# A change to a kernel

A Trainium2 kernel in raw Bass. Each change is traced through the code before it is run; then its result is given, and at the end why.

## The inputs

From the reference program:

~~~python
kernel_name = 'mk_seq_preln_d1_jaxref_r8_515cb0'
~~~

The reference program's inputs, by name, type and shape:

~~~text
L0_attn_x: float32 [8, 512, 256]
L0_attn_Wq: float32 [256, 256]
L0_attn_bq: float32 [256]
L0_attn_Wk: float32 [64, 256]
L0_attn_bk: float32 [64]
L0_attn_Wv: float32 [64, 256]
L0_attn_bv: float32 [64]
L0_attn_Wo: float32 [256, 256]
L0_attn_bo: float32 [256]
L0_ffn_gate_w: float32 [64, 256]
L0_ffn_gu_w: float32 [64, 128, 256]
L0_ffn_dp_w: float32 [64, 256, 64]
L0_ffn_sh_gate_w: float32 [64, 256]
L0_ffn_sh_up_w: float32 [64, 256]
L0_ffn_sh_down_w: float32 [256, 64]
L0_ffn_sh_gate1_w: float32 [1, 256]
~~~

## The kernel

This version passes the check below. Parts that the changes do not touch are left out, as marked.

~~~python
from contextlib import ExitStack
import numpy as np
import concourse.bass as bass
from concourse import mybir
F32 = mybir.dt.float32
F32R = mybir.dt.float32r
BF16 = mybir.dt.bfloat16
I32 = mybir.dt.int32
U32 = mybir.dt.uint32
ALU = mybir.AluOpType
ACT = mybir.ActivationFunctionType
AX = mybir.AxisListType
P = 128
BATCH, SEQ, D = 8, 512, 256
HEADS, KV_HEADS, HEAD_D = 16, 4, 16
KV_D = KV_HEADS * HEAD_D
QK_D = D + KV_D
QKV_D = D + 2 * KV_D
PAIRS_OF_HEADS = HEADS // 2
TILES = SEQ // P
TOKENS = BATCH * SEQ
ALL_TILES = TOKENS // P
KC = D // P
EXPERTS, INNER, TOP = 64, 64, 8
GU = 2 * INNER
# ... lines 26 to 33 stand in the diff
C_IDENT, C_MASK1, C_MASK2, C_TRI, C_PIDX = 0, P, 2 * P, 3 * P, 4 * P
C_COS = 5 * P
C_SIN = C_COS + TILES * 8
C_NSIN = C_SIN + TILES * 8
C_BQKV = C_NSIN + TILES * 8
C_BO = C_BQKV + QKV_D
C_BLK = C_BO + D
C_DSTC = C_BLK + BLOCKS
C_DIGIT = C_DSTC + ALL_TILES * TOP
C_END = C_DIGIT + 4
def held(value):
    return max(value, 0) if isinstance(value, int) else value
def build(nc, x, const, wqkv, wo, wroute, wgu, wdp, wshd, out):
    rows_d = nc.dram_tensor("rows_d", (BLOCKS * P, ROW), F32, kind="Internal").ap()
    res_d = nc.dram_tensor("res_d", (ROUTED, D), F32, kind="Internal").ap()
    x2_d = nc.dram_tensor("x2_d", (TOKENS, D + SHARED), F32, kind="Internal").ap()
    x_v = x.rearrange("b (t p) h -> (b t) p h", p=P)
    x2_v = x2_d.rearrange("(t p) h -> t p h", p=P)
    with ExitStack() as top:
        sem = lambda n: top.enter_context(nc.semaphore(n))
        ksb = lambda n, s, d: top.enter_context(nc.sbuf_tensor(n, s, d))
# ... lines 55 to 60 stand in the diff
        waits_met = sem("waits_met")
        with ExitStack() as ctx:
            sb = lambda n, s, d: ctx.enter_context(nc.sbuf_tensor(n, s, d))
            ps = lambda n, s: ctx.enter_context(nc.psum_tensor(n, s, F32))
            two = lambda n, s, d: [sb(f"{n}{k}", s, d) for k in range(2)]
            taken_up = [0]
            def room(*shape):
                at = taken_up[0]
                taken_up[0] += int(np.prod(shape))
# ... lines 70 to 85 left out
            ks = sb("ks", [P, KV_HEADS, 2, 4, 32], F32R)
# ... lines 87 to 96 left out
            blank = sb("blank", [P, ROW], F32)
# ... lines 98 to 112 left out
            pay = two("pay", [P, TILES, ROW], F32)
# ... lines 114 to 117 left out
            etop = sb("etop", [P, TILES, TOP], F32)
# ... lines 119 to 154 left out
            def blanks_for(b):
                blocks = (b + 1) * SEQ * TOP // P + EXPERTS - 1
                return min(BLANKS, -(-blocks // PIECE))
            UNIT = 5
            SLOTS = PAIRS_OF_HEADS * UNIT
# ... lines 160 to 163 left out
            def banks(h, par, t):
                first = isinstance(h, int) and h * 2 + par == 0
# ... lines 166 to 205 left out
            block = ctx.enter_context(nc.Block())
            @block.sync
            def _(sp):
                for t in range(TILES):
                    sp.dma_start(xin[:, t, :], x_v[t]).then_inc(s_x[t], 16)
                sp.dma_start(cst[:], const).then_inc(s_const, 16)
                sp.dma_start(wqkv_s[:], wqkv).then_inc(s_const, 16)
                sp.dma_start(wo_s[:], wo).then_inc(s_late, 16)
                sp.dma_start(wroute_s[:], wroute).then_inc(s_late, 16)
                sp.dma_start(shd_w[0:INNER, :], wshd).then_inc(s_late, 16)
                def pre(h, par, t, k):
                    tile = (h * 2 + par) * TILES + t
                    if k == -PRE_AT and not (isinstance(h, int) and h * 2 + par == 0):
                        sp.wait_ge(s_xn, held(tile - TILES + 1))
                        sp.dma_start(xin[:, t, :], x_v[bass.ds(tile, 1)].rearrange("a p h -> p (a h)")
                                     ).then_inc(s_x[t], 16)
                def post(h, par, t, k):
                    tile = (h * 2 + par) * TILES + t
                    if k == 0:
                        sp.wait_ge(s_xb, held(tile - 1))
                        sp.dma_start(xr[t % 2][:], x_v[bass.ds(tile, 1)].rearrange("a p h -> p (a h)")
                                     ).then_inc(s_xr[t % 2], 16)
                    if k == 7:
                        sp.wait_ge(s_x2, tile + 1)
                        sp.wait_ge(s_pre, tile + 1)
                        sp.dma_start(x2_v[bass.ds(tile, 1)].rearrange("a p h -> p (a h)"), x2[t % 2][:]
                                     ).then_inc(s_x2out[t % 2], 16)
                program(sp, {"pre": pre, "post": post})
                sp.wait_ge(s_x2out[0], 16 * ALL_TILES // 2)
                sp.wait_ge(s_x2out[1], 16 * ALL_TILES // 2)
# ... lines 236 to 243 stand in the diff
                pool.memset(taken[:], 0.0)
                pool.memset(ks[:].bitcast(F32), 0.0)
                for k in range(2):
                    pool.memset(v1[k][:], 0.0)
                    pool.memset(qs[k][:].bitcast(F32), 0.0)
# ... lines 249 to 253 left out
                for ab in range(2):
                    pool.memset(ks[:, :, ab, 3, ab:ab + 1].bitcast(F32), 1.0)
                    last = pool.memset(ks[:, :, ab, 3, ab + 2:ab + 3].bitcast(F32), 1.0)
                last.then_inc(s_memset, 1)
                pool.wait_ge(s_const, 32)
                def pre(h, par, t, k):
                    tile, u = (h * 2 + par) * TILES + t, t % 2
                    if k == 0:
                        pool.wait_ge(s_ln1, tile + 1)
                        pool.sem_inc(waits_met)
                        pool.tensor_scalar(rstd[u][:], mv[u][:, 1:2], EPS, None, ALU.add).then_inc(s_var1, 1)
# ... lines 265 to 274 left out
                def post(h, par, t, k):
# ... lines 276 to 280 left out
                    if k == 2:
                        pool.wait_ge(s_ln2, tile + 1)
                        pool.sem_inc(waits_met)
                        pool.tensor_scalar(rstd2[u][:], mv2[u][:, 1:2], EPS, None, ALU.add).then_inc(s_var2, 1)
                        pool.wait_ge(s_var2, tile + 1)
                        pool.tensor_tensor(rstd2[u][:], rstd2[u][:], minus_half[:], ALU.pow).then_inc(s_rstd2, 1)
                def route(h, par, k):
                    b = h * 2 + par
                    c = lambda k, n=1: col[:, k:k + n]
                    def chained(ins, step):
                        ins.then_inc(s_pool, 1)
                        pool.wait_ge(s_pool, b * STEPS + step)
                        pool.sem_inc(waits_met)
                    STEPS = 12
                    if k == 0:
# ... lines 296 to 299 left out
                        pool.tensor_copy(pay[par][:, :, C_DST:C_DST + TOP],
                                         cst[:, bass.ds(C_DSTC + b * (TILES * TOP), TILES * TOP)]
                                         .rearrange("p (t k) -> p t k", k=TOP))
                    if k == 2:
                        pool.wait_ge(s_cnt, b + 1)
                        pool.sem_inc(waits_met)
                        chained(pool.tensor_scalar(c(5), c(4), P / 2 - 0.5, 1.0 / P, ALU.add, ALU.mult), 1)
                        chained(pool.tensor_scalar(c(5), c(5), 2.0 ** 23, None, ALU.add), 2)
                        chained(pool.tensor_scalar(c(6), c(5), -(2.0 ** 23), float(P), ALU.add, ALU.mult), 3)
                        pool.tensor_tensor(c(7), c(6), c(1), ALU.subtract).then_inc(s_new, 1)
                        chained(pool.tensor_scalar(c(12), c(0), c(2), 1.0, ALU.add, ALU.add), 4)
# ... lines 311 to 317 stand in the diff
                        chained(pool.tensor_tensor(c(10), c(8), c(1), ALU.subtract), 6)
                        chained(pool.tensor_tensor(c(14), c(10), c(2), ALU.subtract), 7)
                        pool.tensor_tensor(diag[:], cst[0:EXPERTS, C_IDENT:C_IDENT + EXPERTS].unsqueeze(1)
                                           .to_broadcast([EXPERTS, 3, EXPERTS]),
                                           c(12, 3).unsqueeze(2).to_broadcast([EXPERTS, 3, EXPERTS]),
                                           ALU.mult).then_inc(s_diag, 1)
                        chained(pool.tensor_tensor(c(9), c(8), c(7), ALU.add), 8)
                        chained(pool.tensor_scalar(c(11), c(7), 0.0, c(14), ALU.is_gt, ALU.mult), 9)
                        chained(pool.tensor_tensor(c(2), c(2), c(11), ALU.add), 10)
                        chained(pool.tensor_copy(c(0), c(4)), 11)
                        chained(pool.tensor_copy(c(1), c(6)), 12)
                    if k == 11:
                        pool.wait_ge(s_slot, b + 1)
                        pool.sem_inc(waits_met)
                        pool.tensor_scalar(slot_i[par][:], slot_f[:], -1.0, None, ALU.add).then_inc(s_sloti, 1)
                def scatter(h, par, n):
                    b = h * 2 + par
                    if n == 0:
                        pool.wait_ge(s_sloti, b + 1)
                        pool.wait_ge(s_rw, b + 1)
                        pool.sem_inc(waits_met)
                        for piece in range(blanks_for(b) if isinstance(b, int) else BLANKS):
                            pool.wait_ge(s_blank[piece], 16)
                    t, k = divmod(n, TOP)
                    pool.indirect_dma_start(
                        rows_d, bass.IndirectOffsetOnAxis(ap=slot_i[par][:, t, k:k + 1], axis=0),
                        pay[par][:, t, :], None).then_inc(s_scat[par], 16)
# ... lines 345 to 348 left out
            def _(pe):
# ... lines 350 to 352 left out
                def pre(h, par, t, k):
                    tile, u = (h * 2 + par) * TILES + t, t % 2
                    psp, ago = banks(h, par, t)
                    if k == 2:
                        pe.wait_ge(s_xn, tile + 1)
                        pe.wait_ge(s_split, held(4 * (tile - ago + 1) - 1))
                        for c in range(KC):
                            last = pe.transpose(psp[:, 0, c * P:(c + 1) * P], xn[u][:, c * P:(c + 1) * P], ident)
                        last.then_inc(s_xnT_ps, 1)
                    if k == 3:
                        pe.wait_ge(s_xnT, tile + 1)
                        pe.wait_ge(s_split, held(4 * (tile - ago + 1)))
                        for c in range(KC):
                            last = pe.matmul(psp[:, 1, 0:QKV_D], xnT[u][:, c, :], wqkv_s[:, c, :],
                                             start=(c == 0), stop=(c == KC - 1))
                        last.then_inc(s_qkv_ps, 1)
                    if k in (9, 10):
# ... lines 370 to 374 left out
                        for half in range(2):
                            if k == 10:
                                pe.wait_ge(s_split, 4 * tile + half + 1)
                            for n in range(4):
                                last = pe.transpose(psp[:, half, n * P:(n + 1) * P].bitcast(F32R),
# ... lines 380 to 409 left out
                def max_up(h, par, p, beside):
# ... lines 411 to 414 left out
                    for i in range(TILES):
                        last = pe.transpose(ps1[:, 0, i * P:(i + 1) * P].bitcast(F32R), mt[p % 2][:, i, :], ident_r[:])
# ... lines 417 to 449 left out
                def pv(h, par, g, kt):
# ... lines 451 to 455 left out
                    for hh in range(4):
# ... lines 457 to 460 left out
                        last = pe.matmul(psv[32 * hh:32 * hh + 32, kt * P:SEQ], v1[par][:, kt, g, :], rhs,
# ... lines 462 to 464 left out
                def post(h, par, t, k):
                    b = h * 2 + par
                    tile, u = b * TILES + t, t % 2
                    if k == 0:
# ... lines 469 to 474 left out
                        for g in range(KV_HEADS):
                            last = pe.transpose(psq[:, g * P:(g + 1) * P], oT[par][:, g, t * P:(t + 1) * P], ident)
                        last.then_inc(s_o_ps, 1)
                    if k == 1:
                        pe.wait_ge(s_y, tile + 1)
                        for c in range(KC):
                            last = pe.transpose(psq[:, c * P:(c + 1) * P], yb[u][:, c * P:(c + 1) * P], ident)
                        last.then_inc(s_yT_ps, 1)
                    if k == 2:
                        pe.wait_ge(s_yT, tile + 1)
                        for c in range(KC):
                            last = pe.matmul(psq[:, 0:D], yT[u][:, c, :], wo_s[:, c, :],
                                             start=(c == 0), stop=(c == KC - 1))
                        last.then_inc(s_att_ps, 1)
                    if k == 5:
                        pe.wait_ge(s_x2n, tile + 1)
                        for c in range(KC):
                            last = pe.transpose(psq[:, c * P:(c + 1) * P], pay[par][:, t, c * P:(c + 1) * P], ident)
# ... lines 493 to 627 left out
            def _(dve):
# ... lines 629 to 636 left out
                def pre(h, par, t, k):
                    tile, u = (h * 2 + par) * TILES + t, t % 2
                    psp, _ = banks(h, par, t)
# ... lines 640 to 667 left out
                    if k == 8:
# ... lines 669 to 673 left out
                        for ab in range(2):
                            c = slice(16 * ab, 16 * ab + 16)
                            last = dve.tensor_tensor(ks[:, :, ab, 1, c], kf, ks[:, :, ab, 0, c], ALU.subtract)
# ... lines 677 to 743 left out
                def route(h, par, k):
# ... lines 745 to 754 left out
                    if k == 4:
# ... lines 756 to 758 left out
                        dve.tensor_tensor(col[:, 3:4], psq[0:EXPERTS, 1:2], col[:, 3:4], ALU.add).then_inc(s_base, 1)
# ... lines 760 to 767 left out
                    if k == 9:
# ... lines 769 to 773 left out
                        dve.tensor_tensor(place[:], place[:], wide(1), ALU.mult).then_inc(s_pl, 1)
                        dve.wait_ge(s_pl, 4 * b + 2)
                        dve.tensor_tensor(place[:], rank, place[:], ALU.add).then_inc(s_pl, 1)
                        dve.wait_ge(s_pl, 4 * b + 3)
                        dve.tensor_tensor(place[:], place[:], chosen[:], ALU.mult).then_inc(s_pl, 1)
                    if k == 10:
                        dve.wait_ge(s_pl, 4 * b + 4)
                        dve.sem_inc(waits_met)
                        for t in range(TILES):
                            last = dve.max(slot_f[:, t, :], place[:, t, :])
                        last.then_inc(s_slot, 1)
                program(dve, {"pre": pre, "main": main, "post": post, "route": route})
# ... lines 786 to 848 stand in the diff
                                  ALU.mult).then_inc(e_neg, 1)
                dve.wait_ge(e_own_ps, 1)
                dve.tensor_copy(owner[:], psA[:, 0, 0:BLOCKS]).then_inc(e_own, 1)
                dve.wait_ge(e_own, 1)
                dve.tensor_tensor(digits[:], owner[0:1, :].rearrange("o (w r) -> o w r", r=4),
                                  cst[0:1, C_DIGIT:C_END].unsqueeze(1).to_broadcast([1, BLOCKS // 4, 4]),
                                  ALU.mult).then_inc(e_words, 1)
                dve.wait_ge(e_words, 1)
# ... lines 857 to 920 stand in the diff
                pe.matmul(psA[:, 0, 0:BLOCKS], pidx_neg[:], taken[:], start=True, stop=True).then_inc(e_own_ps, 1)
# ... lines 922 to 1103 stand in the diff
    c[:, C_IDENT:C_IDENT + P] = np.eye(P)
    c[:, C_MASK1:C_MASK1 + P] = np.where(p[None, :] > p[:, None], MASKED, 0.0)
    c[:, C_MASK2:C_MASK2 + P] = np.where(p[:, None] > p[None, :], MASKED, 0.0)
    c[:, C_TRI:C_TRI + P] = p[:, None] < p[None, :]
    c[:, C_PIDX:C_PIDX + P] = p[:, None]
    i = np.arange(1, HEAD_D // 2 + 1, dtype=np.float32)
    thetas = np.float32(10000.0) ** (np.float32(-2.0) * (i - np.float32(1.0)) / np.float32(HEAD_D))
    ang = np.arange(1, SEQ + 1, dtype=np.float32)[:, None] * thetas.astype(np.float32)
    for at, table in ((C_COS, np.cos(ang)), (C_SIN, np.sin(ang)), (C_NSIN, -np.sin(ang))):
# ... lines 1113 to 1148 left out
~~~

## The check

Each version is built for the chip and then run in the instruction-level simulator with its race detector on. The run must end, and the outputs must be finite and agree with the reference within bounds. A version can fail by a data race, a semaphore race, a deadlock, NaN or inf, wrong values, a read of memory that it has not written, or a refusal by the build. The simulator fills memory that was never written with NaN and refuses most reads of bytes that still belong to an earlier tile.

## Change 1, to the kernel above

~~~diff
--- before.py
+++ after.py
@@ -26,8 +26,8 @@
 SHARED = 2 * INNER + 1
 ROUTED = TOKENS * TOP
 BLOCKS = ROUTED // P + EXPERTS
-ROW = D + 3 * TOP
-C_IDX, C_RW, C_DST = D, D + TOP, D + 2 * TOP
+ROW = D + 2 * TOP
+C_IDX, C_DST = D, D + TOP
 EPS = 1e-5
 MASKED = -1e30
 SKIP = 65536.0
@@ -55,6 +55,7 @@
         cst = ksb("cst", [P, C_END], F32)
         shd_w = ksb("shd_w", [P, D], F32)
         taken = ksb("taken", [EXPERTS, BLOCKS], F32)
+        rw_all = ksb("rw_all", [P, ALL_TILES * TOP], F32)
         ident = cst[:, C_IDENT:C_IDENT + P]
         wgu_s = ksb("wgu_s", [P, EXPERTS * KC * GU], F32)
         e_w = sem("weights_in")
@@ -236,8 +237,8 @@
             @block.gpsimd
             def _(pool):
                 pool.memset(blank[:, 0:C_IDX], 0.0)
-                pool.memset(blank[:, C_IDX:C_RW], -1.0)
-                pool.memset(blank[:, C_RW:ROW], 0.0)
+                pool.memset(blank[:, C_IDX:C_DST], -1.0)
+                pool.memset(blank[:, C_DST:ROW], 0.0)
                 pool.memset(ones_f[:], 1.0)
                 pool.memset(minus_half[:], -0.5)
                 pool.memset(col[:], 0.0)
@@ -311,7 +312,8 @@
                         chained(pool.tensor_scalar(c(13), c(1), c(2), 1.0, ALU.add, ALU.add), 5)
                     if k == 4:
                         pool.wait_ge(s_erec, b + 1)
-                        pool.tensor_tensor(pay[par][:, :, C_RW:C_RW + TOP], etop[:],
+                        pool.tensor_tensor(rw_all[:, bass.ds(b * (TILES * TOP), TILES * TOP)]
+                                           .rearrange("p (t k) -> p t k", k=TOP), etop[:],
                                            erec[:].to_broadcast([P, TILES, TOP]), ALU.mult).then_inc(s_rw, 1)
                     if k == 5:
                         pool.wait_ge(s_base, b + 1)
@@ -786,63 +788,87 @@
         with ExitStack() as ctx:
             sb = lambda n, s, d: ctx.enter_context(nc.sbuf_tensor(n, s, d))
             ps = lambda n, s: ctx.enter_context(nc.psum_tensor(n, s, F32))
-            wdp_s = sb("wdp_s", [P, EXPERTS * D], F32)
+            PAIRS = BLOCKS // 2
+            G, R, Y = 16, 4, 12
+            wdp_s = sb("wdp_s", [INNER, EXPERTS * D], F32)
             owner = sb("owner", [P, BLOCKS], F32)
             digits = sb("digits", [1, BLOCKS // 4, 4], F32)
             words_f = sb("words_f", [1, BLOCKS // 4], F32)
             words = sb("words", [1, BLOCKS // 4], I32)
             pidx_neg = sb("pidx_neg", [EXPERTS, P], F32)
-            G, R = 16, 4
             xg = sb("xg", [P, G, ROW], F32)
-            xT = sb("xT", [P, 2, KC, P], F32)
-            sg = sb("sg", [P, 2, INNER], F32)
-            inner = sb("inner", [P, 2, P], F32)
-            innerT = sb("innerT", [P, 2, P], F32)
-            y = sb("y", [P, G, D], F32)
+            xT = sb("xT", [P, 2, 2, KC, P], F32)
+            inner = sb("inner", [P, 2, 2, INNER], F32)
+            innerT = sb("innerT", [INNER, 2, 2, P], F32)
+            y = sb("y", [P, Y, D], F32)
             hit = sb("hit", [P, G // R, R, TOP], F32)
-            hits = sb("hits", [P, G // R, R, 2, TOP], F32)
-            picked = sb("picked", [P, G // R, R, 2], F32)
+            picked = sb("picked", [P, G // R, R], F32)
             dst_i = sb("dst_i", [P, G], I32)
+            yk = sb("yk", [P, 2, TOP, D], F32)
+            xs = sb("xs", [P, 2, D + SHARED], F32)
+            act_s = sb("act_s", [P, 2, INNER], F32)
+            half_t = sb("half_t", [P, 2, 1], F32)
+            sh = sb("sh", [P, 2, INNER], F32)
+            shT = sb("shT", [INNER, 2, P], F32)
+            acc = sb("acc", [P, 2, D], F32)
+            fin = sb("fin", [P, 2, D], F32)
             psA = ps("psA", [P, 2, SEQ])
             psB = ps("psB", [P, 2, SEQ])
-            psC = ps("psC", [P, 2, SEQ])
             psD = ps("psD", [P, 2, SEQ])
-            (e_wdp, e_zero_dve, e_zero, e_neg, e_own_ps, e_own, e_words, e_a_ps, e_a, e_b_ps, e_sg, e_in, e_c_ps, e_c, e_d_ps, e_d,
-             e_hit, e_hits, e_pick, e_dst) = [sem(n) for n in (
-                 "down_weights_in zeros_dve zeros pidx_negated owner_psum owner_ready words_ready xgT_psum xgT_ready gu_psum silu_ready "
+            psS = ps("psS", [P, SEQ])
+            psY = ps("psY", [P, SEQ])
+            (e_wdp, e_neg, e_own_ps, e_own, e_words, e_a_ps, e_a, e_b_ps, e_sg, e_in, e_c_ps, e_c, e_d_ps, e_d,
+             e_hit, e_hits, e_pick, e_dst, c_silu, c_half, c_sh, c_t_ps, c_t, c_y_ps, c_acc, c_fin) = [sem(n) for n in (
+                 "down_weights_in pidx_negated owner_psum owner_ready words_ready xgT_psum xgT_ready gu_psum silu_ready "
                  "inner_ready innerT_psum innerT_ready down_psum yrow_ready hit_ready hits_ready picked_ready "
-                 "dst_ready").split()]
+                 "dst_ready shared_silu shared_gate sh_ready shT_psum shT_ready shared_psum sum_step fin_ready").split()]
             e_x = [sem(f"xg_in{k}") for k in range(G)]
-            e_out = [sem(f"y_out{k}") for k in range(G)]
-            ROUNDS, TURN = BLOCKS // G, 3
+            e_out = [sem(f"y_out{k}") for k in range(Y)]
+            c_in = [sem(f"yk_in{k}") for k in range(2)]
+            c_out = [sem(f"fin_out{k}") for k in range(2)]
+            out_v = out.rearrange("b (t p) h -> (b t) p h", p=P)
+            rows_v = rows_d.rearrange("(j p) r -> j p r", p=P)
+            res_v = res_d.rearrange("(t p k) h -> t p (k h)", p=P, k=TOP)
+            STEPS = PAIRS + 4
+            LOADED_BEFORE, SUMMED_AFTER, SUM_STEPS = 20, 9, 4
+            def complete(tile):
+                return min(BLOCKS, (tile // TILES + 1) * SEQ * TOP // P + EXPERTS - 1)
+            def every(tile):
+                return 4 if tile // TILES == BATCH - 2 else 8
+            def load_turn(tile):
+                return complete(tile) + LOADED_BEFORE + every(tile) * (tile % TILES)
+            def sum_step(tile):
+                return (complete(tile) + every(tile) * (tile % TILES)) // 2 + SUMMED_AFTER
+            late_sums = [tile for tile in range(ALL_TILES) if sum_step(tile) + SUM_STEPS >= STEPS]
+            def tile_at(step):
+                return [(tile, step - sum_step(tile)) for tile in range(ALL_TILES)
+                        if tile not in late_sums and 0 <= step - sum_step(tile) <= SUM_STEPS]
             block = ctx.enter_context(nc.Block())
-            def rounds(eng, *stages):
-                def blocks(n, ks):
-                    for k in ks:
-                        for behind, stage in stages:
-                            back = k < behind
-                            if (isinstance(n, int) and not 0 <= n * G + k - behind < BLOCKS
-                                    and stage.__name__ != "load_offsets"):
-                                continue
-                            stage(n - 1 if back else n, (k - behind) % G)
-                blocks(0, range(G))
-                blocks(1, range(G))
-                with eng.Fori(0, (ROUNDS - 2) // TURN) as turn:
-                    for r in range(TURN):
-                        blocks(turn * TURN + (2 + r), range(G))
-                blocks(ROUNDS, range(max(behind for behind, _ in stages)))
             @block.sync
             def _(sp):
-                rows_v = rows_d.rearrange("(j p) r -> j p r", p=P)
-                def load(n, k):
-                    if isinstance(n, int) and n == 0 and k == 4:
-                        sp.dma_start(wdp_s[0:INNER, :], wdp).then_inc(e_wdp, 16)
-                    j = n * G + k
-                    sp.wait_ge(e_a_ps, held(j - G + 1))
-                    sp.wait_ge(e_in, held(j - G + 1))
-                    sp.dma_start(xg[:, k, :], rows_v[bass.ds(j, 1)].rearrange("a p r -> p (a r)")
-                                 ).then_inc(e_x[k], 16)
-                rounds(sp, (0, load))
+                def load_tile(tile):
+                    for n in range(Y):
+                        written = (complete(tile) - n + Y - 1) // Y
+                        sp.wait_ge(e_out[n], 16 * written)
+                    if tile >= 2:
+                        sp.wait_ge(c_acc, TOP * (tile - 1))
+                        sp.wait_ge(c_sh, tile - 1)
+                    sp.dma_start(yk[:, tile % 2].rearrange("p k h -> p (k h)"), res_v[tile]).then_inc(c_in[tile % 2], 16)
+                    sp.dma_start(xs[:, tile % 2], x2_v[tile]).then_inc(c_in[tile % 2], 16)
+                tile = 0
+                for j in range(BLOCKS):
+                    if j == 4:
+                        sp.dma_start(wdp_s[:], wdp).then_inc(e_wdp, 16)
+                    if j >= G:
+                        sp.wait_ge(e_a_ps, (j - G) // 2 + 1)
+                        sp.wait_ge(e_pick, (j - G) // R + 1)
+                    sp.dma_start(xg[:, j % G, :], rows_v[j]).then_inc(e_x[j % G], 16)
+                    while tile < ALL_TILES and load_turn(tile) <= j:
+                        load_tile(tile)
+                        tile += 1
+                while tile < ALL_TILES:
+                    load_tile(tile)
+                    tile += 1
             @block.vector
             def _(dve):
                 dve.tensor_scalar(pidx_neg[:], cst[0:EXPERTS, C_PIDX:C_PIDX + P], -1.0, None,
@@ -857,64 +883,149 @@
                 dve.tensor_reduce(words_f[:], digits[:], AX.X, ALU.add).then_inc(e_words, 1)
                 dve.wait_ge(e_words, 2)
                 dve.tensor_copy(words[:], words_f[:]).then_inc(e_words, 1)
-                dve.memset(wdp_s[INNER:P, EXPERTS * D // 2:EXPERTS * D], 0.0).then_inc(e_zero_dve, 1)
-                dve.wait_ge(e_zero, 1)
-                def pick(n, k):
-                    if k % R != 0:
-                        return
-                    j, m = n * G + k, k // R
-                    q = n * (G // R) + m
+                def pick(q):
+                    m, k = q % (G // R), q * R % G
                     for r in range(R):
-                        dve.wait_ge(e_x[k + r], 16 * (n + 1))
-                    own = owner[:, bass.ds(j, R)].unsqueeze(2).to_broadcast([P, R, TOP])
+                        dve.wait_ge(e_x[k + r], 16 * (q * R // G + 1))
+                    own = owner[:, q * R:q * R + R].unsqueeze(2).to_broadcast([P, R, TOP])
                     dve.tensor_tensor(hit[:, m], xg[:, k:k + R, C_IDX:C_IDX + TOP], own,
                                       ALU.is_equal).then_inc(e_hit, 1)
                     dve.wait_ge(e_hit, q + 1)
-                    dve.tensor_tensor(hits[:, m], xg[:, k:k + R, C_RW:C_RW + 2 * TOP].rearrange(
-                        "p r (a k) -> p r a k", a=2), hit[:, m].unsqueeze(2).to_broadcast([P, R, 2, TOP]),
-                        ALU.mult).then_inc(e_hits, 1)
+                    dve.tensor_tensor(hit[:, m], xg[:, k:k + R, C_DST:C_DST + TOP], hit[:, m],
+                                      ALU.mult).then_inc(e_hits, 1)
                     dve.wait_ge(e_hits, q + 1)
-                    dve.tensor_reduce(picked[:, m], hits[:, m], AX.X, ALU.add).then_inc(e_pick, 1)
-                def destine(n, k):
-                    if k % R != 0:
-                        return
-                    m = k // R
-                    dve.wait_ge(e_pick, n * (G // R) + m + 1)
-                    for r in range(R):
-                        dve.wait_ge(e_out[k + r], 16 * n)
-                    dve.tensor_scalar(dst_i[:, k:k + R], picked[:, m, :, 1], SKIP, None, ALU.add).then_inc(e_dst, 1)
-                def gated(n, k):
-                    j = n * G + k
-                    dve.wait_ge(e_sg, j + 1)
-                    dve.wait_ge(e_pick, n * (G // R) + k // R + 1)
-                    dve.wait_ge(e_c_ps, held(j - 1))
-                    dve.scalar_tensor_tensor(out=inner[:, k % 2, 0:INNER], in0=sg[:, k % 2, :],
-                                             scalar=picked[:, k // R, k % R, 0:1], in1=psB[:, k % 2, INNER:GU],
-                                             op0=ALU.mult, op1=ALU.mult).then_inc(e_in, 1)
-                def innerT_copy(n, k):
-                    j = n * G + k
-                    dve.wait_ge(e_c_ps, j + 1)
-                    dve.wait_ge(e_d_ps, held(j - 1))
-                    dve.tensor_copy(innerT[:, k % 2, :], psC[:, k % 2, 0:P]).then_inc(e_c, 1)
-                rounds(dve, (2, innerT_copy), (1, gated), (3, destine), (0, pick))
+                    dve.tensor_reduce(picked[:, m], hit[:, m], AX.X, ALU.add).then_inc(e_pick, 1)
+                def destine(q):
+                    k = q * R % G
+                    dve.wait_ge(e_pick, q + 1)
+                    if q * R >= G:
+                        for r in range(R):
+                            j = q * R + r - G
+                            dve.wait_ge(e_out[j % Y], 16 * (j // Y + 1))
+                    dve.tensor_scalar(dst_i[:, k:k + R], picked[:, q % (G // R)], SKIP, None,
+                                      ALU.add).then_inc(e_dst, 1)
+                def gated(i):
+                    dve.wait_ge(e_sg, i + 1)
+                    up = psB[:, i % 2, 0:2 * GU].rearrange("p (b u i) -> p b u i", b=2, u=2)[:, :, 1, :]
+                    dve.tensor_tensor(inner[:, i % 2], inner[:, i % 2], up, ALU.mult).then_inc(e_in, 1)
+                def innerT_copy(i):
+                    dve.wait_ge(e_c_ps, i + 1)
+                    if i >= 2:
+                        dve.wait_ge(e_d_ps, i - 1)
+                    dve.tensor_copy(innerT[:, i % 2], psB[0:INNER, i % 2, 2 * GU:2 * GU + 2 * P]
+                                    .rearrange("p (b n) -> p b n", b=2)).then_inc(e_c, 1)
+                def shared(tile):
+                    u = tile % 2
+                    dve.wait_ge(c_half, tile + 1)
+                    dve.tensor_scalar(half_t[:, u], half_t[:, u], 0.5, 0.5, ALU.mult, ALU.add).then_inc(c_silu, 1)
+                    dve.wait_ge(c_silu, 2 * tile + 2)
+                    if tile >= 2:
+                        dve.wait_ge(c_t_ps, tile - 1)
+                    dve.scalar_tensor_tensor(out=sh[:, u], in0=act_s[:, u], scalar=half_t[:, u],
+                                             in1=xs[:, u, D + INNER + 1:D + SHARED],
+                                             op0=ALU.mult, op1=ALU.mult).then_inc(c_sh, 1)
+                def add(tile, k):
+                    u = tile % 2
+                    if k == 0:
+                        dve.wait_ge(c_in[u], 32 * (tile // 2 + 1))
+                    else:
+                        dve.wait_ge(c_acc, TOP * tile + k)
+                    at = tile * TOP + k
+                    dve.scalar_tensor_tensor(out=acc[:, u], in0=yk[:, u, k], scalar=rw_all[:, at:at + 1],
+                                             in1=xs[:, u, 0:D] if k == 0 else acc[:, u],
+                                             op0=ALU.mult, op1=ALU.add).then_inc(c_acc, 1)
+                def finish(tile):
+                    u = tile % 2
+                    dve.wait_ge(c_acc, TOP * (tile + 1))
+                    dve.wait_ge(c_y_ps, tile + 1)
+                    if tile >= 2:
+                        dve.wait_ge(c_out[u], 16 * (tile // 2))
+                    dve.tensor_tensor(fin[:, u], psY[:, 0:D], acc[:, u], ALU.add).then_inc(c_fin, 1)
+                pick(0)
+                destine(0)
+                for i in range(STEPS):
+                    if 0 <= i - 1 < PAIRS:
+                        gated(i - 1)
+                    if 0 <= i - 2 < PAIRS:
+                        innerT_copy(i - 2)
+                    if i % 2 == 1 and (i + 1) * 2 < BLOCKS:
+                        pick((i + 1) // 2)
+                        destine((i + 1) // 2)
+                    for tile, s in tile_at(i):
+                        if s == 0:
+                            shared(tile)
+                        if s < SUM_STEPS:
+                            add(tile, 2 * s)
+                            add(tile, 2 * s + 1)
+                        else:
+                            finish(tile)
+                for tile in late_sums:
+                    shared(tile)
+                    for k in range(TOP):
+                        add(tile, k)
+                    finish(tile)
             @block.scalar
             def _(act):
-                def xT_copy(n, k):
-                    j = n * G + k
-                    act.wait_ge(e_a_ps, j + 1)
-                    act.wait_ge(e_b_ps, held(j - 1))
-                    act.copy(xT[:, k % 2], psA[:, k % 2, 0:D].rearrange("p (k n) -> p k n", k=KC)).then_inc(e_a, 1)
-                def silu(n, k):
-                    j = n * G + k
-                    act.wait_ge(e_b_ps, j + 1)
-                    act.wait_ge(e_in, held(j - 1))
-                    act.activation(sg[:, k % 2, :], psB[:, k % 2, 0:INNER], ACT.Silu).then_inc(e_sg, 1)
-                def y_copy(n, k):
-                    j = n * G + k
-                    act.wait_ge(e_d_ps, j + 1)
-                    act.wait_ge(e_out[k], 16 * n)
-                    act.copy(y[:, k, :], psD[:, k % 2, 0:D]).then_inc(e_d, 1)
-                rounds(act, (0, xT_copy), (1, silu), (3, y_copy))
+                def xT_copy(i):
+                    act.wait_ge(e_a_ps, i + 1)
+                    if i >= 2:
+                        act.wait_ge(e_b_ps, i - 1)
+                    act.copy(xT[:, i % 2], psA[:, i % 2, :].rearrange("p (b k n) -> p b k n", b=2, k=KC)).then_inc(e_a, 1)
+                def silu(i):
+                    act.wait_ge(e_b_ps, i + 1)
+                    if i >= 2:
+                        act.wait_ge(e_c_ps, i - 1)
+                    gate = psB[:, i % 2, 0:2 * GU].rearrange("p (b u i) -> p b u i", b=2, u=2)[:, :, 0, :]
+                    act.activation(inner[:, i % 2], gate, ACT.Silu).then_inc(e_sg, 1)
+                def y_copy(i):
+                    act.wait_ge(e_d_ps, i + 1)
+                    for j in (2 * i, 2 * i + 1):
+                        if j >= Y:
+                            act.wait_ge(e_out[j % Y], 16 * (j // Y))
+                    act.copy(y[:, 2 * i % Y:2 * i % Y + 2, :].rearrange("p b h -> p (b h)"), psD[:, i % 2, :]).then_inc(e_d, 1)
+                def shared(tile):
+                    u = tile % 2
+                    act.wait_ge(c_in[u], 32 * (tile // 2 + 1))
+                    if tile >= 2:
+                        act.wait_ge(c_sh, tile - 1)
+                    act.activation(act_s[:, u], xs[:, u, D:D + INNER], ACT.Silu).then_inc(c_silu, 1)
+                    act.activation(half_t[:, u], xs[:, u, D + INNER:D + INNER + 1], ACT.Tanh, scale=0.5).then_inc(c_half, 1)
+                def shT_copy(tile):
+                    u = tile % 2
+                    act.wait_ge(c_t_ps, tile + 1)
+                    if tile >= 2:
+                        act.wait_ge(c_y_ps, tile - 1)
+                    act.copy(shT[:, u], psS[0:INNER, 0:P]).then_inc(c_t, 1)
+                def store(tile):
+                    act.wait_ge(c_fin, tile + 1)
+                    act.dma_start(out_v[tile], fin[:, tile % 2, :]).then_inc(c_out[tile % 2], 16)
+                stored = 0
+                for i in range(STEPS):
+                    if i < PAIRS:
+                        xT_copy(i)
+                    if 0 <= i - 1 < PAIRS:
+                        silu(i - 1)
+                    if 0 <= i - 3 < PAIRS:
+                        y_copy(i - 3)
+                    for tile, s in tile_at(i):
+                        if s == 0:
+                            shared(tile)
+                        if s == 2:
+                            shT_copy(tile)
+                    while stored not in late_sums and sum_step(stored) + SUM_STEPS < i:
+                        store(stored)
+                        stored += 1
+                for tile in late_sums:
+                    shared(tile)
+                    shT_copy(tile)
+                    while stored < tile:
+                        store(stored)
+                        stored += 1
+                while stored < ALL_TILES:
+                    store(stored)
+                    stored += 1
+                for k in range(2):
+                    act.wait_ge(c_out[k], 16 * ALL_TILES // 2)
             @block.tensor
             def _(pe):
                 pe.wait_ge(e_neg, 1)
@@ -922,182 +1033,94 @@
                 pe.wait_ge(e_words, 3)
                 pe.wait_ge(e_w, 16 * 2 * TILES)
                 offsets = {}
-                def load_offsets(n, k):
-                    if k == 0:
-                        first = -1 if not isinstance(n, int) or n > 0 else 0
-                        count = (0 if isinstance(n, int) and n == ROUNDS else G // 4) - first
-                        _, values = nc.values_load_multi_w_load_instructions(
-                            words[0:1, bass.ds(n * (G // R) + first, count)], engines=(mybir.EngineType.PE,),
-                            min_val=0, max_val=EXPERTS ** 4 - 1)
-                        for w in range(count):
-                            for r in range(4):
-                                at = 6 * r - 8
-                                offsets[4 * (first + w) + r] = (
-                                    (values[w] >> at) & ((EXPERTS - 1) * D) if at > 0 else
-                                    (values[w] & ((EXPERTS - 1) << 6 * r)) * (1 << -at))
-                def turn_x(n, k):
-                    j = n * G + k
-                    pe.wait_ge(e_x[k], 16 * (n + 1))
-                    pe.wait_ge(e_a, held(j - 1))
-                    for c in range(KC):
-                        last = pe.transpose(psA[:, k % 2, c * P:(c + 1) * P], xg[:, k, c * P:(c + 1) * P], ident)
+                def load_offsets(j):
+                    _, values = nc.values_load_multi_w_load_instructions(
+                        words[0:1, j // 4:j // 4 + 4], engines=(mybir.EngineType.PE,), min_val=0, max_val=EXPERTS ** 4 - 1,
+                        skip_runtime_bounds_check_because="each word is four owners below 64 in base 64")
+                    for w in range(4):
+                        for r in range(4):
+                            at = 6 * r - 8
+                            offsets[j + 4 * w + r] = (
+                                (values[w] >> at) & ((EXPERTS - 1) * D) if at > 0 else
+                                (values[w] & ((EXPERTS - 1) << 6 * r)) * (1 << -at))
+                def turn_x(i):
+                    if i >= 2:
+                        pe.wait_ge(e_a, i - 1)
+                    for b in range(2):
+                        j = 2 * i + b
+                        pe.wait_ge(e_x[j % G], 16 * (j // G + 1))
+                        for c in range(KC):
+                            last = pe.transpose(psA[:, i % 2, (b * KC + c) * P:(b * KC + c + 1) * P],
+                                                xg[:, j % G, c * P:(c + 1) * P], ident)
                     last.then_inc(e_a_ps, 1)
-                def gate_up(n, k):
-                    j = n * G + k
-                    off = offsets[k - G if k >= G - 1 else k]
-                    pe.wait_ge(e_a, j + 1)
-                    pe.wait_ge(e_in, held(j - 1))
-                    for c in range(KC):
-                        last = pe.matmul(psB[:, k % 2, 0:GU], xT[:, k % 2, c, :], wgu_s[:, bass.ds(off + c * GU, GU)],
-                                         start=(c == 0), stop=(c == KC - 1))
+                def gate_up(i):
+                    pe.wait_ge(e_a, i + 1)
+                    if i >= 2:
+                        pe.wait_ge(e_c, i - 1)
+                    for b in range(2):
+                        off = offsets[2 * i + b]
+                        for c in range(KC):
+                            last = pe.matmul(psB[:, i % 2, b * GU:(b + 1) * GU], xT[:, i % 2, b, c, :],
+                                             wgu_s[:, bass.ds(off + c * GU, GU)], start=(c == 0), stop=(c == KC - 1))
                     last.then_inc(e_b_ps, 1)
-                def turn_inner(n, k):
-                    j = n * G + k
-                    pe.wait_ge(e_in, j + 1)
-                    pe.wait_ge(e_c, held(j - 1))
-                    pe.transpose(psC[:, k % 2, 0:P], inner[:, k % 2, :], ident).then_inc(e_c_ps, 1)
-                def down(n, k):
-                    j = n * G + k
-                    off = offsets[k - G if k >= G - 3 else k]
-                    if isinstance(n, int) and j == 0:
+                def turn_inner(i):
+                    pe.wait_ge(e_in, i + 1)
+                    for b in range(2):
+                        last = pe.transpose(psB[0:INNER, i % 2, 2 * GU + b * P:2 * GU + (b + 1) * P],
+                                            inner[:, i % 2, b, :], ident)
+                    last.then_inc(e_c_ps, 1)
+                def down(i):
+                    if i == 0:
                         pe.wait_ge(e_wdp, 16)
-                        pe.wait_ge(e_zero, 2)
-                        pe.wait_ge(e_zero_dve, 1)
-                    pe.wait_ge(e_c, j + 1)
-                    pe.wait_ge(e_d, held(j - 1))
-                    pe.matmul(psD[:, k % 2, 0:D], innerT[:, k % 2, :], wdp_s[:, bass.ds(off, D)],
-                              start=True, stop=True).then_inc(e_d_ps, 1)
-                rounds(pe, (0, load_offsets), (0, turn_x), (1, gate_up), (2, turn_inner), (3, down))
+                    pe.wait_ge(e_c, i + 1)
+                    if i >= 2:
+                        pe.wait_ge(e_d, i - 1)
+                    for b in range(2):
+                        off = offsets[2 * i + b]
+                        last = pe.matmul(psD[:, i % 2, b * D:(b + 1) * D], innerT[:, i % 2, b, :],
+                                         wdp_s[:, bass.ds(off, D)], start=True, stop=True)
+                    last.then_inc(e_d_ps, 1)
+                def turn_shared(tile):
+                    pe.wait_ge(c_sh, tile + 1)
+                    if tile >= 1:
+                        pe.wait_ge(c_t, tile)
+                    pe.transpose(psS[0:INNER, 0:P], sh[:, tile % 2, :], ident).then_inc(c_t_ps, 1)
+                def down_shared(tile):
+                    pe.wait_ge(c_t, tile + 1)
+                    if tile >= 1:
+                        pe.wait_ge(c_fin, tile)
+                    pe.matmul(psY[:, 0:D], shT[:, tile % 2, :], shd_w[0:INNER, :], start=True, stop=True).then_inc(c_y_ps, 1)
+                for i in range(STEPS):
+                    if i % 8 == 0 and i < PAIRS:
+                        load_offsets(2 * i)
+                    if i < PAIRS:
+                        turn_x(i)
+                    if 0 <= i - 1 < PAIRS:
+                        gate_up(i - 1)
+                    if 0 <= i - 2 < PAIRS:
+                        turn_inner(i - 2)
+                    if 0 <= i - 3 < PAIRS:
+                        down(i - 3)
+                    for tile, s in tile_at(i):
+                        if s == 1:
+                            turn_shared(tile)
+                        if s == 3:
+                            down_shared(tile)
+                for tile in late_sums:
+                    turn_shared(tile)
+                    down_shared(tile)
             @block.gpsimd
             def _(pool):
-                pool.memset(inner[:], 0.0).then_inc(e_zero, 1)
-                pool.wait_ge(e_zero, 1)
-                pool.memset(wdp_s[INNER:P, 0:EXPERTS * D // 2], 0.0).then_inc(e_zero, 1)
-                def scatter(n, k):
-                    j = n * G + k
-                    pool.wait_ge(e_dst, n * (G // R) + k // R + 1)
-                    pool.wait_ge(e_d, j + 1)
-                    pool.sem_inc(waits_met)
+                for j in range(BLOCKS):
+                    if j % R == 0:
+                        pool.wait_ge(e_dst, j // R + 1)
+                    if j % 2 == 0:
+                        pool.wait_ge(e_d, j // 2 + 1)
                     pool.indirect_dma_start(
-                        res_d, bass.IndirectOffsetOnAxis(ap=dst_i[:, k:k + 1], axis=0), y[:, k, :], None,
-                        bounds_check=ROUTED - 1, oob_is_err=False).then_inc(e_out[k], 16)
-                rounds(pool, (0, scatter))
-                for k in range(G):
-                    pool.wait_ge(e_out[k], 16 * ROUNDS)
-        with ExitStack() as ctx:
-            sb = lambda n, s, d: ctx.enter_context(nc.sbuf_tensor(n, s, d))
-            ps = lambda n, s: ctx.enter_context(nc.psum_tensor(n, s, F32))
-            R = 4
-            yk = sb("yk", [P, R, TOP, D], F32)
-            xs = sb("xs", [P, R, D + SHARED], F32)
-            sig = sb("sig", [P, 2, INNER + 1], F32)
-            prod = sb("prod", [P, 2, INNER], F32)
-            sh = sb("sh", [P, 2, P], F32)
-            shT = sb("shT", [P, 2, P], F32)
-            acc = sb("acc", [P, 2, D], F32)
-            fin = sb("fin", [P, 2, D], F32)
-            psS = ps("psS", [P, 2, SEQ])
-            psY = ps("psY", [P, 2, SEQ])
-            ON_PE = 2
-            (c_zero, c_sig, c_prod, c_sh, c_t_ps, c_t, c_y_ps, c_acc, c_fin) = [sem(n) for n in (
-                "zero_padding sigmoid_ready product_ready sh_ready shT_psum shT_ready added_psum sum_ready "
-                "fin_ready").split()]
-            c_in = [sem(f"yk_in{k}") for k in range(R)]
-            c_out = [sem(f"fin_out{k}") for k in range(2)]
-            block = ctx.enter_context(nc.Block())
-            def tiles(eng, *stages):
-                def some(n, ks):
-                    for k in ks:
-                        for behind, stage in stages:
-                            if not isinstance(n, int) or 0 <= n * R + k - behind < ALL_TILES:
-                                stage(n - 1 if k < behind else n, (k - behind) % R)
-                some(0, range(R))
-                with eng.Fori(1, ALL_TILES // R) as n:
-                    some(n, range(R))
-                some(ALL_TILES // R, range(max(behind for behind, _ in stages)))
-            @block.sync
-            def _(sp):
-                res_v = res_d.rearrange("(t p k) h -> t p k h", p=P, k=TOP)
-                def load(n, k):
-                    j = n * R + k
-                    sp.wait_ge(c_acc, held(j - R + 1))
-                    sp.wait_ge(c_y_ps, held(j - R + 1))
-                    sp.dma_start(yk[:, k], res_v[bass.ds(j, 1)].rearrange("a p k h -> p (a k) h")
-                                 ).then_inc(c_in[k], 16)
-                    sp.dma_start(xs[:, k], x2_v[bass.ds(j, 1)].rearrange("a p h -> p (a h)")
-                                 ).then_inc(c_in[k], 16)
-                tiles(sp, (0, load))
-            @block.gpsimd
-            def _(pool):
-                pool.memset(sh[:], 0.0).then_inc(c_zero, 1)
-                pool.wait_ge(c_zero, 1)
-                pool.memset(shT[:], 0.0).then_inc(c_zero, 1)
-            @block.scalar
-            def _(act):
-                out_v = out.rearrange("b (t p) h -> (b t) p h", p=P)
-                def sigmoid(n, k):
-                    j = n * R + k
-                    act.wait_ge(c_in[k], 32 * (n + 1))
-                    act.wait_ge(c_sh, held(j - 1))
-                    act.activation(sig[:, k % 2, :], xs[:, k, D:D + INNER + 1], ACT.Sigmoid).then_inc(c_sig, 1)
-                def shT_copy(n, k):
-                    j = n * R + k
-                    act.wait_ge(c_t_ps, j + 1)
-                    act.wait_ge(c_y_ps, held(j - 1))
-                    act.copy(shT[:, k % 2, :], psS[:, k % 2, 0:P]).then_inc(c_t, 1)
-                def store(n, k):
-                    j = n * R + k
-                    act.wait_ge(c_fin, j + 1)
-                    act.dma_start(out_v[bass.ds(j, 1)].rearrange("a p h -> p (a h)"), fin[:, k % 2, :]
-                                  ).then_inc(c_out[k % 2], 16)
-                tiles(act, (0, sigmoid), (1, shT_copy), (3, store))
-                for k in range(2):
-                    act.wait_ge(c_out[k], 16 * ALL_TILES // 2)
-            @block.tensor
-            def _(pe):
-                pe.wait_ge(c_zero, 2)
-                def turn(n, k):
-                    j = n * R + k
-                    pe.wait_ge(c_sh, j + 1)
-                    pe.wait_ge(c_t, held(j - 1))
-                    pe.transpose(psS[:, k % 2, 0:P], sh[:, k % 2, :], ident).then_inc(c_t_ps, 1)
-                def add(n, k):
-                    j = n * R + k
-                    pe.wait_ge(c_in[k], 32 * (n + 1))
-                    pe.wait_ge(c_fin, held(j - 1))
-                    at = psY[:, k % 2, 0:D]
-                    pe.matmul(at, ident, xs[:, k, 0:D], start=True, stop=False)
-                    for c in range(ON_PE):
-                        pe.matmul(at, ident, yk[:, k, c, :], start=False, stop=False)
-                    pe.wait_ge(c_t, j + 1)
-                    pe.matmul(at, shT[:, k % 2, :], shd_w[:], start=False, stop=True).then_inc(c_y_ps, 1)
-                tiles(pe, (1, turn), (2, add))
-            @block.vector
-            def _(dve):
-                dve.wait_ge(c_zero, 2)
-                def gated(n, k):
-                    j = n * R + k
-                    dve.wait_ge(c_in[k], 32 * (n + 1))
-                    dve.tensor_tensor(prod[:, k % 2, :], xs[:, k, D:D + INNER], xs[:, k, D + INNER + 1:D + SHARED],
-                                      ALU.mult).then_inc(c_prod, 1)
-                    dve.wait_ge(c_prod, j + 1)
-                    dve.wait_ge(c_sig, j + 1)
-                    dve.wait_ge(c_t_ps, held(j - 1))
-                    dve.scalar_tensor_tensor(out=sh[:, k % 2, 0:INNER], in0=sig[:, k % 2, 0:INNER],
-                                             scalar=sig[:, k % 2, INNER:INNER + 1], in1=prod[:, k % 2, :],
-                                             op0=ALU.mult, op1=ALU.mult).then_inc(c_sh, 1)
-                def total(n, k):
-                    dve.wait_ge(c_in[k], 32 * (n + 1))
-                    dve.tensor_reduce(acc[:, k % 2, :], yk[:, k, ON_PE:TOP].rearrange("p k h -> p h k"), AX.X,
-                                      ALU.add).then_inc(c_acc, 1)
-                def finish(n, k):
-                    j = n * R + k
-                    dve.wait_ge(c_acc, j + 1)
-                    dve.wait_ge(c_y_ps, j + 1)
-                    dve.wait_ge(c_out[k % 2], held(16 * (n * 2 + k // 2)))
-                    dve.tensor_tensor(fin[:, k % 2, :], psY[:, k % 2, 0:D], acc[:, k % 2, :], ALU.add
-                                      ).then_inc(c_fin, 1)
-                tiles(dve, (0, gated), (2, finish), (1, total))
+                        res_d, bass.IndirectOffsetOnAxis(ap=dst_i[:, j % G:j % G + 1], axis=0), y[:, j % Y, :], None,
+                        bounds_check=ROUTED - 1, oob_is_err=False).then_inc(e_out[j % Y], 16)
+                for n in range(Y):
+                    pool.wait_ge(e_out[n], 16 * ((BLOCKS - n + Y - 1) // Y))
 def constants():
     c = np.zeros((P, C_END), np.float32)
     p = np.arange(P)
~~~

### Trace

1. Hunks in order.
 - Constants: ROW drops from 280 to 272; C_RW is gone; C_IDX=256, C_DST=264.
 - Top: adds `rw_all` [128, 256], written at route k==4 in place of `pay`'s C_RW part. The `blank` memsets are re-split.
 - Second phase: the rounds become unrolled loops over block pairs. Buffers xT, inner, innerT, y (12 slots), hit, picked, yk, xs, act_s, half_t, sh, shT, acc and fin; PSUM psA, psB, psD, psS, psY. The third phase is folded in through `sum_step`, `load_turn` and `tile_at`, with semaphores c_silu, c_half, c_sh, c_t_ps, c_t, c_y_ps, c_acc, c_fin, c_in and c_out. The zeroing memsets go, with e_zero and e_zero_dve.

2. Constants: BLOCKS = 32768/128 + 64 = 320, PAIRS = 160, STEPS = 164, ALL_TILES = 32, TOP = 8. C_END = 1956.

3. SBUF bytes in the second phase. Top: cst 7824, shd_w 1024, taken 1280, rw_all 1024, wgu_s 65536, sum 76688. Phase: wdp_s 65536, owner 1280, digits 1280, words_f and words 640, pidx_neg 512, xg 17408, xT 4096, inner 1024, innerT 2048, y 12288, hit 512, picked and dst_i 128, yk 16384, xs 3080, act_s 512, half_t 8, sh 512, shT 1024, acc 2048, fin 2048, sum 132368. The total is 209056. The Trainium skill's SBUF page gives about 208 KiB usable, so about 3,800 bytes remain; rounding each tensor to 32 bytes adds well under 200. PSUM: 2+2+2+1+1 = 8 banks, exactly full. The first phase's total cannot be formed; its change is +1024 -32 -256 bytes.

4. Are the C_RW removal and `rw_all` sound? Pool writes 32 columns per b at offset 32b, and the add reads `at = tile*TOP + k`, which is 32b + 8t + k. The indices match. The write is in the earlier Block, under `s_rw`, which `scatter` waits on. The blank ranges 0:256, 256:264 and 264:272 cover ROW.

5. Do the dropped memsets leave unwritten reads? innerT and wdp_s now have 64 partitions, and both are fully written. sh and shT are [128, 64] and [64, 128], fully written by `shared` and `shT_copy`. The contraction uses `shd_w[0:INNER, :]`. No padding is read.

6. Pair pipeline. psB bank i%2 holds gate/up in 0:256 and innerT in 256:512. `gate_up(i)` waits e_c ≥ i-1, so the bank's last reader (i-2) has finished. `turn_inner(i)` waits e_in ≥ i+1, after silu and gated have read the bank; innerT_copy waits e_c_ps. No two engines meet in the bank. The second `start=True` clears bits only after the b=0 group has ended, and the data stays. psA (e_a), psD (e_d), xT (e_b_ps), innerT (e_d_ps) and inner (e_c_ps ≥ i-1) close the same way. y slot j%12 is guarded by e_out ≥ 16*(j//12), which is scatter j-12. xg is guarded by e_a_ps and e_pick; block 16 waits for 1 and 1, which are pair 0 and pick 0.

7. c_silu is raised by both ACT and VectorE, and VectorE waits for 2*tile+2. Could ACT's silu of tile+1 stand in for VectorE's own increment? For tiles 24 and 25, ACT reaches shared(25) at step 154 after y_copy(151), which needs down(151), which needs innerT_copy(151) at VectorE step 153, after shared(24) at step 152. That is ordered. With the wider spacing of 4 it is also ordered.

8. The summing schedule. complete(tile) = min(320, 32(b+1)+63): 95, 127, ..., 287, 319. With every = 8, sum_step for batch 0 is 56, 60, 64, 68; batch 1 gives 72 to 84; batch 5 gives 136, 140, 144, 148. Each tile adds at s = 0..3 and finishes at s = 4, so tile 0 adds in steps 56..59 and finishes at 60, where tile 1 starts. `tile_at` lists by rising tile, so finish(0) precedes shared(1). Batch 7 starts at 159+9 = 168 ≥ 160, so tiles 28..31 are late and sequential.

9. Batch 6 has `every` = 4: sum_step(24) = 287//2+9 = 152, sum_step(25) = 291//2+9 = 154, then 156 and 158. Tile 27 gives 158+4 = 162 < 164, so none of the four is late. Spacing is 2 steps while a tile adds during 4. Do the loads keep up? load_tile(25) comes at j = 311 and waits c_acc ≥ 192, which tile 23 reaches at step 151; VectorE's pick there needs only blocks up to 307. Loads are fine up to here.

10. Does the counting of c_acc survive the overlap? The add reads:
`dve.wait_ge(c_acc, TOP * tile + k)` for k > 0, one `then_inc(c_acc, 1)` per add, and nothing else raises c_acc.
 - Before step 152: tiles 0..23 give 192.
 - Step 152: add(24,0), add(24,1) → 194. Step 153: k=2,3 → 196.
 - Step 154: tile_at gives (24, 2) and (25, 0). add(24,4) waits 196, giving 197; add(24,5) waits 197, giving 198.
 - Then shared(25), and add(25,0), which waits only c_in, gives 199.
 - add(25,1) waits for 8*25+1 = 201. The count is 199.
 The two missing increments are add(24,6) and add(24,7), which stand in step 155 of the same VectorE stream, behind this wait. VectorE never passes it.

11. Can anything else release it? c_acc has no other increment in the printed second phase. The remaining engines then stop in turn: PE and ACT on e_in, e_c and e_pick chains, SP on c_acc, Pool on e_dst or e_d. The stall does not depend on timing.

12. Remaining places before step 154. load_tile reads res_v rows while scatters write other rows; the blocks counted by `complete` are awaited through e_out. Whether the race check separates rows under indirect offsets is not shown, though `blanks_for` already lets scatters run beside later blank writes in the same tensor. psS (c_t), psY (c_fin), shT (c_y_ps), fin (c_out) and sh (c_t_ps) have their waits. The unrolled register loads in `load_offsets`, 20 of four words, rest on a builder allocation not printed.

13. Weighing: the c_acc wait for tile 25 is certain on every schedule. A register or first-phase space refusal, or a race report on res_d, would come earlier but is only possible. The forecast is that VectorE hangs at add(25,1) and the run deadlocks.

Verdict before the run: it deadlocks (chance of passing: 3 in 100).

### Result

The version deadlocked.

~~~text
DeadlockException: Deadlock detected!
simulate(): machine quiescent with 7 timeline(s) still parked — deadlock:
  Core 0: DVE waits for an instruction of its own.
  The program has branches, so an instruction said to be still to come may never run.
  Core 0: DVE is stuck at I-14829 (TensorScalarPtr, kernel.py:934): sum_step (Sem213) is 199 and must be >= 201. DVE I-14829 (TensorScalarPtr, kernel.py:934) would add 1, but DVE is stuck at it; 56 more instructions would add to it.
  Core 0: PE is stuck at I-25329 (RegisterAlu, just before kernel.py:1063): innerT_ready (Sem200) is 153 and must be >= 154. DVE I-14834 (TensorCopy, kernel.py:915) would add 1, but comes 3 instructions after I-14829, where DVE is stuck; 6 more instructions would add to it.
  Core 0: ACT is stuck at I-16825 (EventSemaphore, just before kernel.py:979): gu_psum (Sem196) is 155 and must be >= 156. PE I-25359 (Matmult, kernel.py:1063) would add 1, but comes 11 instructions after I-25329, where PE is stuck; 4 more instructions would add to it.
  Core 0: PL is stuck at I-26782 (RegisterMove, just before kernel.py:1119): yrow_ready (Sem202) is 153 and must be >= 154. ACT I-16830 (TensorCopy, kernel.py:985) would add 1, but comes 3 instructions after I-16825, where ACT is stuck; 6 more instructions would add to it.
  Core 0: SP is stuck at I-12183 (EventSemaphore, just before kernel.py:856): sum_step (Sem213) is 199 and must be >= 200. DVE I-14829 (TensorScalarPtr, kernel.py:934) would add 1, but DVE is stuck at it; 56 more instructions would add to it.
~~~

## Trying a fix

Step 10 found this fault: DVE I-14829 is `add(25, 1)`, holding `sum_step` (`c_acc`) at 199 against 201. SP's 200 is `load_tile(26)`. All three `c_acc` formulas assume tile order; each needs the add's position in issue order, which keeps the spacing of 4.

~~~diff
--- before.py
+++ after.py
@@ -844,4 +844,9 @@
                 return [(tile, step - sum_step(tile)) for tile in range(ALL_TILES)
                         if tile not in late_sums and 0 <= step - sum_step(tile) <= SUM_STEPS]
+            add_order = [(tile, k) for step in range(STEPS) for tile, s in tile_at(step) if s < SUM_STEPS
+                         for k in (2 * s, 2 * s + 1)]
+            add_order += [(tile, k) for tile in late_sums for k in range(TOP)]
+            def added(tile, k):
+                return add_order.index((tile, k)) + 1
             block = ctx.enter_context(nc.Block())
             @block.sync
@@ -852,5 +857,5 @@
                         sp.wait_ge(e_out[n], 16 * written)
                     if tile >= 2:
-                        sp.wait_ge(c_acc, TOP * (tile - 1))
+                        sp.wait_ge(c_acc, added(tile - 2, TOP - 1))
                         sp.wait_ge(c_sh, tile - 1)
                     sp.dma_start(yk[:, tile % 2].rearrange("p k h -> p (k h)"), res_v[tile]).then_inc(c_in[tile % 2], 16)
@@ -930,5 +935,5 @@
                         dve.wait_ge(c_in[u], 32 * (tile // 2 + 1))
                     else:
-                        dve.wait_ge(c_acc, TOP * tile + k)
+                        dve.wait_ge(c_acc, added(tile, k - 1))
                     at = tile * TOP + k
                     dve.scalar_tensor_tensor(out=acc[:, u], in0=yk[:, u, k], scalar=rw_all[:, at:at + 1],
@@ -937,5 +942,5 @@
                 def finish(tile):
                     u = tile % 2
-                    dve.wait_ge(c_acc, TOP * (tile + 1))
+                    dve.wait_ge(c_acc, added(tile, TOP - 1))
                     dve.wait_ge(c_y_ps, tile + 1)
                     if tile >= 2:
~~~

`add(25, 1)` now waits for 199, `add(24, 6)` for 198, and `load_tile(26)` for 202, which step 155 reaches using blocks up to 315, already loaded. `load_tile(27)` likewise follows step 157. Each wait names an earlier add of the same stream. No semaphore or memory is added. The risk is a second fault in the overlapped or late tiles, or a race on `res_d`, hidden until now. Chance of passing: 84 in 100.

The patched version passed the check.

The build and the check accept the patch, and the run includes the overlapped and the late tiles; it was not run on a chip. It cures the fault and gives up neither the spacing of 4 nor an overlap. The forecast's "Each wait names an earlier add of the same stream" holds for VectorE's waits only: SP's names a VectorE add. No hunk was run alone.

## Why change 1 failed

The deciding rule, from the code and the message, is that a wait cannot be met by increments behind it on its own engine. Before the change, `total` raised `c_acc` once per tile, in tile order, so a count named a tile. With only the `add` wait mended, SP's 200 could be met before tile 24's last two adds had read `yk`. A chip would hang too (not run): the Trainium skill's page on debugging hangs names unsatisfiable semaphore waits as a cause.

The trace in hindsight. The forecast before the failing run was right, and step 10 decided it. It rests on the start steps 152 and 154 of step 9, which hold. Step 11 names an `e_pick` chain for PE and ACT that the report does not show: PE waits for `innerT_ready` (`e_c`), and ACT for `gu_psum` (`e_b_ps`), which PE raises. The open doubts of steps 12 and 13 are settled for the simulator: the failing version built and ran to step 154, so neither space nor registers refused it, and the patched version passed without a race report on `res_d`. The step 12 remark on `blanks_for` rested partly on left-out lines. Step 7 found the shared `c_silu` ordered; the patched version keeps it and passed.

To carry over. When work items that share one running counter are interleaved on an engine, compare the spacing of their starts with their length in the tightest case, and count the increments already issued before each wait of the later item. For a wait on another engine, check which increment its count then stands for, since it can be met too early.
